# A change to a kernel

A Trainium2 kernel in raw Bass. Each change is traced through the code before it is run; then its result is given, and at the end why.

## The inputs

The reference program's inputs, by name, type and shape:

~~~text
x: float32 [128, 512]
src: int32 [2176]
dst: int32 [2176]
L0_gnn_W: float32 [8, 512, 64]
L0_gnn_a: float32 [8, 128, 1]
L0_ffn_r_w1: float32 [512, 128]
L0_ffn_r_b1: float32 [128]
L0_ffn_r_w2: float32 [128, 3]
L0_ffn_r_b2: float32 [3]
L0_ffn_wq0: float32 [512, 512]
L0_ffn_wk0: float32 [512, 512]
L0_ffn_wv0: float32 [512, 512]
L0_ffn_wo0: float32 [512, 512]
L0_ffn_wq1: float32 [512, 512]
L0_ffn_wk1: float32 [512, 256]
L0_ffn_wv1: float32 [512, 256]
L0_ffn_wo1: float32 [512, 512]
L0_ffn_wq2: float32 [512, 512]
L0_ffn_wk2: float32 [512, 64]
L0_ffn_wv2: float32 [512, 64]
L0_ffn_wo2: float32 [512, 512]
L1_gnn_norm1_g: float32 [512]
L1_gnn_norm1_b: float32 [512]
L1_gnn_norm2_g: float32 [512]
L1_gnn_norm2_b: float32 [512]
L1_gnn_W_conv: float32 [512, 512]
L1_gnn_b_conv: float32 [512]
L1_gnn_Wq: float32 [512, 512]
L1_gnn_Wk: float32 [512, 512]
L1_gnn_Wv: float32 [512, 512]
L1_gnn_Wo: float32 [512, 512]
L1_gnn_proj: float32 [256, 64]
L1_ffn_w_q: float32 [512, 512]
L1_ffn_keys: float32 [8, 256, 2, 32]
L1_ffn_weight_down_embed: float32 [2048, 512]
L1_ffn_weight_up_embed: float32 [2048, 512]
L2_gnn_virt_h: float32 [1, 512]
L2_gnn_virt_edge_index: int32 [2, 1]
L2_gnn_Wq: float32 [512, 512]
L2_gnn_Wk: float32 [512, 512]
L2_gnn_Wv: float32 [512, 512]
L2_gnn_bn_gamma: float32 [512]
L2_gnn_bn_beta: float32 [512]
L2_ffn_gate_Wk: float32 [512, 512]
L2_ffn_gate_bk: float32 [512]
L2_ffn_expert_queries: float32 [8, 512]
L2_ffn_Wqkv: float32 [8, 1536, 512]
L2_ffn_bqkv: float32 [8, 1536]
L2_ffn_Wo: float32 [8, 512, 512]
L2_ffn_bo: float32 [8, 512]
L2_ffn_g1: float32 [8, 512]
L2_ffn_be1: float32 [8, 512]
L2_ffn_W1: float32 [8, 64, 512]
L2_ffn_bf1: float32 [8, 64]
L2_ffn_W2: float32 [8, 512, 64]
L2_ffn_bf2: float32 [8, 512]
L2_ffn_g2: float32 [8, 512]
L2_ffn_be2: float32 [8, 512]
L3_gnn_W1: float32 [512, 512]
L3_gnn_b1: float32 [512]
L3_gnn_W2: float32 [512, 512]
L3_gnn_b2: float32 [512]
L3_gnn_W3: float32 [512, 512]
L3_gnn_b3: float32 [512]
L3_ffn_router_w: float32 [512, 8]
L3_ffn_router_b: float32 [8]
L3_ffn_Wi: float32 [8, 512, 2048]
L3_ffn_Wh: float32 [8, 512, 2048]
L3_ffn_b: float32 [8, 2048]
L3_ffn_Wo: float32 [8, 512, 512]
L3_ffn_bo: float32 [8, 512]
~~~

## The kernel

This version passes the check below. Parts that the changes do not touch are left out, as marked.

~~~python
from contextlib import ExitStack
import concourse.bass as bass
from concourse import mybir
F32 = mybir.dt.float32
BF16 = mybir.dt.bfloat16
I32 = mybir.dt.int32
U32 = mybir.dt.uint32
ALU = mybir.AluOpType
ACT = mybir.ActivationFunctionType
AX = mybir.AxisListType
P = 128
D = 512
CH = D // P
H = 8
DH = D // H
EDGES_PER_PARTITION = 2176 // P
EPS = 1e-5
SUBLAYERS = 8
PERF_N = 64
# ... lines 20 to 31 left out
DENSE_USED = {
    "l0_W": ("gqa_k_projected", 1),
    "perf_wq": ("perf_qk_projected", 1), "perf_wk": ("perf_qk_projected", 1), "perf_wv": ("perf_v_projected", 1),
    "conv": ("conv_h_projected", 1), "perf_wo": ("perf_o_projected", 2),
# ... lines 36 to 40 left out
DENSE = list(DENSE_USED)
SLOTS = 6
STEPS = {
    "gat_tensor_steps": [("gat_ht_projected", 2), ("gat_s_projected", 1), ("edges_counted", 1), ("gat_scored", 2),
# ... lines 45 to 51 left out
    "route_vector_steps": [("route_rows_ready", 1), ("route_mean_ready", 1), ("route_hidden_ready", 1), ("route_logits_ready", 1),
                           ("route_selected", 1), ("gcn_deg_ready", 1), ("adjacency_ready", 2), ("mean_sd_ready", 1),
                           ("gcn_sd_ready", 1)],
    "gqa_tensor_steps": [("gqa_q_projected", 1), ("gqa_k_projected", 1), ("gqa_scored", 2), ("gqa_v_projected", 1),
                         ("gqa_prob_transposed", 2), ("gqa_attended", 1)],
    "gqa_vector_steps": [("gqa_wq_copied", 4), ("gqa_k_ready", 1), ("gqa_max_ready", 2), ("gqa_prob_ready", 2),
# ... lines 58 to 73 stand in the diff
                          ("gate_scored", 1), ("gated_transposed", 1), ("be2_shared", 1)],
    "exph_vector_steps": [("exph_k_ready", 1), ("exph_clipped", 2), ("exph_weights_ready", 2), ("exph_h_ready", 1),
                          ("gate_max_ready", 1), ("gated_ready", 1), ("gated_t_ready", 1)],
    "exph_scalar_steps": [("exph_q_ready", 1), ("exph_exp_ready", 2), ("exph_v_ready", 1),
# ... lines 78 to 101 left out
def build(nc, A, out):
    ctx = ExitStack()
    signals = {}
    def sig(name):
        name = STEP_BASE.get(name, (name, 0))[0]
        if name not in signals:
            signals[name] = ctx.enter_context(nc.semaphore(name))
        return signals[name]
    def at(name, value):
        return sig(name), STEP_BASE.get(name, (name, 0))[1] + value
    with ctx:
        def sb(name, shape, dt=F32):
            return ctx.enter_context(nc.sbuf_tensor(name, shape, dt))
        ps = ctx.enter_context(nc.psum_tensor("ps", [P, 8, 512], F32))
        dense = sb("dense", [P, SLOTS, CH * D])
        ew = sb("ew", [P, 2, 4 * CH * D])
# ... lines 118 to 139 left out
        ident = sb("ident", [P, P])
        iota_i = sb("iota_i", [P, P], I32)
        iota_f = sb("iota_f", [P, P])
        minus_half = sb("minus_half", [P, CH])
        ones = sb("ones", [P, P])
        src_i = sb("src_i", [P, EDGES_PER_PARTITION], I32)
# ... lines 146 to 152 stand in the diff
        gcn_sd = sb("gcn_sd", [P, P])
        mean_ds = sb("mean_ds", [P, P])
        gcn_ds = sb("gcn_ds", [P, P])
        mean_col = sb("mean_col", [P, 1])
# ... lines 157 to 160 left out
        y_t = sb("y_t", [P, CH, P])
        z_t = sb("z_t", [P, CH, P])
        acc = sb("acc", [P, D])
        qk_t = sb("qk_t", [P, 2 * CH, P])
        v = sb("v", [P, H * (DH + 1)])
        prob_store = sb("prob_store", [P, 4 * 4 * (DH + 1)])
        prob = prob_store[:, 0:H * P].rearrange("p (h n) -> p h n", h=H)
        prob_t = sb("prob_t", [P, H, P])
        ctxv = sb("ctxv", [P, D])
# ... lines 170 to 172 left out
        x1_t = sb("x1_t", [P, CH, P])
# ... lines 174 to 194 left out
        r_hcol = sb("r_hcol", [P, 1])
        r_p = sb("r_p", [1, 8])
        r_top = sb("r_top", [1, 8])
        selected = sb("selected", [1, 8], U32)
# ... lines 199 to 205 stand in the diff
        best = sb("best", [P, 4, TOPK])
        negbest = sb("negbest", [P, 4])
        picksum = sb("picksum", [P, H])
        pickinv = sb("pickinv", [P, H])
# ... lines 210 to 216 left out
        ew_slots = ew[:].rearrange("p u (k n) -> p (u k) n", k=4)
        gqa_wq_all = ew_slots[:, 0:3, :]
        gqa_wk_all = ew_slots[:].rearrange("p (k b) n -> p k b n", b=2)[:, 1:4, 1, :]
        gqa_wv, gqa_wo = (ew_slots[:, k, :].rearrange("p (c n) -> p c n", c=CH) for k in (4, 6))
        gqa_wq, gqa_wk = (tile.rearrange("p (m c n) -> p m c n", m=CH, c=CH) for tile in (big[:], dense[:, 0, :]))
        def l2_wqk(u):
            return ew[:, u, 0:2 * CH * D].rearrange("p (c n) -> p c n", c=CH)
        def l2_wv(u):
            return ew[:, u, 2 * CH * D:3 * CH * D].rearrange("p (c n) -> p c n", c=CH)
        def wo_of(u):
            return ew[:, u, 3 * CH * D:4 * CH * D].rearrange("p (c n) -> p c n", c=CH)
        def l3_rows(slot):
            return ew[:, slot // 4, slot % 4 * CH * D:(slot % 4 + 1) * CH * D] if slot < 8 else dense[:, slot - 8, :]
        def l3_w(n, j):
            return [l3_rows(slots[j]).rearrange("p (c n) -> p c n", c=CH) for slots in LSTM_SLOTS[n]]
        landed, so_far = {}, [0] * SLOTS
        for n, name in enumerate(DENSE):
            so_far[n % SLOTS] += 32 if name == "peer_tables" else 16
            landed[name] = so_far[n % SLOTS]
        def slot(name):
            return dense[:, DENSE.index(name) % SLOTS, :]
        def matrix(name, n=D):
# ... lines 239 to 248 stand in the diff
        peer_work, peer_work2 = (tile[:, :].rearrange("p (b n) -> p b n", b=2) for tile in (t1, h2))
        wide = big[:, :].rearrange("p (a n) -> p a n", a=2)
        kv_sb = prob_store[:, :].rearrange("p (b n) -> p b n", b=4)
        peer_all, peer_exp, peer_rest, peer_pick = (
            tile.rearrange("p (b n) -> p b n", b=4) for tile in (
                big[:, 0:4 * PICKS], big[:, 4 * PICKS:8 * PICKS], prob_t[:].rearrange("p h n -> p (h n)"),
                prob_store[:, 0:4 * PICKS]))
        h_t = (ctx_t, x1_t)
# ... lines 257 to 262 left out
        gathered_t = {2: z_t[:], 3: qk_t[:, 0:CH, :], 4: z_t[:]}
        routed_h = {2: x1, 3: h2, 4: x1}
        routed_out = {2: ctxv[:], 3: qk_t[:, CH:2 * CH, :].rearrange("p c n -> p (c n)"), 4: ctxv[:]}
        order = sb("order", [P, E], U32)
        def bank(b):
            return ps[:, b, :]
        def bank_heads(b):
            return ps[:, b, :].rearrange("p (h d) -> p h d", h=H)
        def ctx_half(copy, a):
            r = slice(DH * a, DH * a + DH)
            pt = ps[r, a, 0:CH * PERF_N].rearrange("p (c n) -> p c n", c=CH)
            copy(x1_t[r, :, 0:PERF_N], pt)
            return copy(x1_t[r, :, PERF_N:P], pt[:, :, PERF_N - 1:PERF_N].broadcast_to([DH, CH, P - PERF_N]))
# ... lines 276 to 279 left out
        def _(sp):
            def load_dense(name):
                n = DENSE.index(name)
                if n >= SLOTS:
                    done, value = DENSE_USED[DENSE[n - SLOTS]]
                    sp.wait_ge(*at(done, value))
                s = sig(f"dense_landed{n % SLOTS}")
                if name == "peer_tables":
                    sp.dma_start(peer_down, A["peer_down"][:, :, 0:PICKS]).then_inc(s, 16)
                    sp.dma_start(peer_up, A["peer_up"][0:PICKS, :].rearrange("(c p) n -> p c n", p=P)).then_inc(s, 16)
                elif name == "l0_W":
                    sp.dma_start(slot(name)[:, 0:CH * D // 2], A[name][:, 0:CH * D // 2]) \
                        .then_inc(sig("gat_w_first_landed"), 16)
                    sp.dma_start(slot(name)[:, CH * D // 2:], A[name][:, CH * D // 2:]).then_inc(s, 16)
                else:
                    sp.dma_start(slot(name), A[name].rearrange("p c n -> p (c n)")).then_inc(s, 16)
            def load_l2(e, u):
                sp.dma_start(l2_wqk(u), A["l2_wqk"][e]).then_inc(sig(f"l2_wqk_landed{u}"), 16)
                sp.dma_start(l2_wv(u), A["l2_wv"][e]).then_inc(sig(f"l2_wv_landed{u}"), 16)
                sp.dma_start(wo_of(u), A["l2_wo"][e]).then_inc(sig(f"l2_wo_landed{u}"), 16)
                sp.dma_start(ew1[:, u], A["l2_w1"][e]).then_inc(sig(f"l2_small_landed{u}"), 16)
                sp.dma_start(ew2[:, u], A["l2_w2"][e]).then_inc(sig(f"l2_small_landed{u}"), 16)
            def load_l2_rows(e, u):
                sp.dma_start(erows[:, u], A["l2_rows"][e].rearrange("(a r) n -> a r n", a=1)
                             .broadcast_to([P, 5, D])).then_inc(sig(f"l2_rows_landed{u}"), 16)
            def load_lstm(e, j, slot):
                sp.dma_start(l3_rows(slot), A["l3_w"][e][j]).then_inc(sig(f"l3_landed{slot}"), 16)
            def load_biases(e, u, rows):
                sp.dma_start(erows[rows, u, 0:3, :], A["l3_brow"][e].rearrange("(a r) n -> a r n", a=1)
                             .broadcast_to([rows.stop - rows.start, 3, D])).then_inc(sig(f"l3_biases_landed{u}"), 16)
# ... lines 310 to 340 stand in the diff
            load_l2(0, 0)
            load_dense(DENSE[SLOTS + 1])
            load_l2(1, 1)
            for name in DENSE[SLOTS + 2:]:
                load_dense(name)
            def reload_wqk(n):
                sp.wait_ge(*at("l2_qk_projected", n * 2 - 2))
                sp.dma_start(l2_wqk(n % 2), A["l2_wqk"][n]).then_inc(sig(f"l2_wqk_landed{n % 2}"), 16)
            def reload_wv(n):
                sp.wait_ge(*at("l2_v_projected", n - 1))
                sp.dma_start(l2_wv(n % 2), A["l2_wv"][n]).then_inc(sig(f"l2_wv_landed{n % 2}"), 16)
# ... lines 352 to 354 left out
            for n in range(2, E):
                u = n % 2
                sp.wait_ge(*at("l2_o_projected", n * 2 - 2))
                sp.dma_start(wo_of(u), A["l2_wo"][n]).then_inc(sig(f"l2_wo_landed{u}"), 16)
# ... lines 359 to 361 left out
                sp.dma_start(ew1[:, u], A["l2_w1"][n]).then_inc(sig(f"l2_small_landed{u}"), 16)
                sp.dma_start(ew2[:, u], A["l2_w2"][n]).then_inc(sig(f"l2_small_landed{u}"), 16)
# ... lines 364 to 378 left out
            low, high, whole = slice(0, DH), slice(DH, P), slice(0, P)
            def expert_of_rank(r):
                return sp.value_load(order[0:1, r:r + 1], min_val=0, max_val=E - 1)
# ... lines 382 to 441 left out
        def _(pool):
            pool.memset(ident[:], 0.0).then_inc(sig("pool_cleared"), 1)
            pool.memset(gat_r[:], 0.0).then_inc(sig("pool_cleared"), 1)
            pool.memset(minus_half[:], -0.5).then_inc(sig("const_ready"), 1)
            pool.memset(ones[:], 1.0).then_inc(sig("const_ready"), 1)
            pool.iota(iota_i[:], pattern=[[1, P]], base=0, channel_multiplier=0).then_inc(sig("iota_ready"), 1)
            pool.wait_ge(*at("pool_cleared", 2))
            pool.affine_select(out=ident[:], in_=ident[:], compare_op=ALU.not_equal, fill=1.0, base=0,
# ... lines 450 to 462 left out
                pool.wait_ge(*at("bn_var_ready", k + 1))
                pool.tensor_tensor(bn_rstd[:], bn_mv[:, :, 1], minus_half[:], ALU.pow).then_inc(sig("bn_rstd_ready"), 1)
            layer_norm_rstd(0)
# ... lines 466 to 473 stand in the diff
            layer_norm_rstd(3)
            def pair_sums(k):
                for h in (2 * k, 2 * k + 1):
# ... lines 477 to 484 left out
            def diagonal(k):
# ... lines 486 to 488 left out
                pool.tensor_scalar(x1_t[:, 0, :], ident[:], pickinv[:, 2 * k:2 * k + 1], None, ALU.mult) \
# ... lines 490 to 524 left out
            pool.affine_select(out=upper, in_=ones[:], compare_op=ALU.is_gt, fill=0.0, base=0,
# ... lines 526 to 530 left out
        def _(act):
            for tile, name in ((src_i[:], "src"), (dst_i[:], "dst")):
                act.dma_start(tile, A[name]).then_inc(sig("edges_landed"), 16)
            act.preload_act_table(ACT.Exp)
            def layer_norm_t(k):
                for half in range(2):
                    act.wait_ge(*at("y_transposed", 2 * k + half + 1))
                    last = nc.scalar.copy(y_t[:, 2 * half:2 * half + 2, :].rearrange("p c n -> p (c n)"),
                                          ps[:, 7 - half, 0:2 * P])
                last.then_inc(sig("y_t_ready"), 1)
            def exps(scores_max, done, n, scale, halves=range(2)):
                for a in halves:
                    act.wait_ge(*at(scores_max, n * 2 + (a + 1)))
                    for g in range(4):
                        s = 4 * a + g
                        last = nc.scalar.activation(prob[:, s, :], ps[:, 3 + a, g * P:(g + 1) * P], ACT.Exp,
# ... lines 547 to 549 left out
            for half in range(2):
                act.wait_ge(*at("gat_ht_projected", half + 1))
                nc.scalar.copy(qk_t[:, 2 * half:2 * half + 2, :].rearrange("p c n -> p (c n)"), ps[:, half, 0:2 * P]) \
                    .then_inc(sig("gat_ht_ready"), 1)
            for h in range(H):
                if h % 4 == 0:
                    act.wait_ge(*at("gat_max_ready", h // 4 + 1))
                nc.scalar.activation(prob[:, h, :], prob[:, h, :], ACT.Exp, bias=nmax[:, h:h + 1],
                                     accum_out=rsum[:, h:h + 1]).then_inc(sig("gat_prob_ready"), 1)
            act.wait_ge(*at("gat_prob_transposed", 2))
            nc.scalar.copy(prob_t[:, 4:8, :].rearrange("p h n -> p (h n)"), bank(6)).then_inc(sig("gat_prob_t_ready1"), 1)
            act.wait_ge(*at("gat_out_ready", 1))
            nc.scalar.activation(t1[:], ctxv[:], ACT.Exp, bias=small[:, 0:1], accum_out=small[:, 1:2]) \
# ... lines 563 to 567 left out
            act.wait_ge(*at("gqa_wk_landed", 48))
            act.wait_ge(*at("route_selected", 1))
            variant = act.value_load(selected[0:1, 0:1], min_val=0, max_val=2)
            for m in range(CH):
                nc.scalar.copy(gqa_wk[:, m].rearrange("p c n -> p (c n)"),
                               gqa_wk_all[:, bass.ds(variant, 1), m * CH * P:(m + 1) * CH * P]
                               .rearrange("p k n -> p (k n)")).then_inc(sig("gqa_wk_copied"), 1)
            act.wait_ge(*at("gqa_q_projected", 1))
            nc.scalar.copy(qk_t[:, 0:CH, :].rearrange("p c n -> p (c n)"), bank(0)).then_inc(sig("gqa_q_ready"), 1)
            exps("gqa_max_ready", "gqa_exps_ready", 0, DH ** -0.5)
            act.wait_ge(*at("gqa_prob_transposed", 2))
            nc.scalar.copy(prob_t[:, 4:8, :].rearrange("p h n -> p (h n)"), bank(7)).then_inc(sig("gqa_prob_t_ready1"), 1)
# ... lines 580 to 591 stand in the diff
                r = slice(DH * a, DH * a + DH)
                last = nc.scalar.copy(pair_v[r, :, a, 0:DH],
                                      ps[r, 1, :].rearrange("p (g a d) -> p g a d", g=4, a=2)[:, :, a, :])
            last.then_inc(sig("perf_v_ready"), 1)
            for w in (1, 0):
# ... lines 597 to 601 left out
                last.then_inc(sig("perf_exp_ready"), 1)
            act.wait_ge(*at("conv_h_projected", 1))
            nc.scalar.copy(ctxv[:], bank(3)).then_inc(sig("conv_h_ready"), 1)
            act.wait_ge(*at("perf_kv_done", 1))
            for k in (1, 3):
                nc.scalar.copy(kv_sb[:, k, :], ps[:, KV_BANKS[k], 0:4 * (DH + 1)]).then_inc(sig("perf_kv_ready_act"), 1)
            act.wait_ge(*at("perf_q_transposed", 1))
            nc.scalar.copy(prob_t[:, 4:8, :].rearrange("p h n -> p (h n)"), bank(5)).then_inc(sig("perf_q_t_ready1"), 1)
# ... lines 610 to 615 left out
            ctx_half(nc.scalar.copy, 1).then_inc(sig("perf_ctx_t_ready1"), 1)
            layer_norm_t(3)
            act.wait_ge(*at("peer_q_projected", 2))
            nc.scalar.mul(qk_t[:, 2:4, :].rearrange("p c n -> p (c n)"), ps[:, 5, 0:2 * P], (1.0 + EPS) ** -0.5) \
# ... lines 620 to 622 left out
            nc.scalar.activation(x1_t[:, 2:4, :].rearrange("p c n -> p (c n)"), ps[:, 5, 0:2 * P],
                                 ACT.Gelu_apprx_tanh).then_inc(sig("peer_gelu_ready"), 1)
            act.preload_act_table(ACT.Exp)
            def diagonal(k):
# ... lines 627 to 629 left out
                nc.scalar.mul(x1_t[:, 1, :], ident[:], pickinv[:, 2 * k + 1:2 * k + 2]).then_inc(sig("peer_diag_ready1"), 1)
            for k in range(H // 2):
# ... lines 632 to 635 left out
                if k == 2:
                    act.wait_ge(*at("gate_folded", 1))
                    nc.scalar.copy(ctxv[0:E, :], ps[0:E, 0, :]).then_inc(sig("gate_fold_ready"), 1)
# ... lines 639 to 647 left out
            nc.scalar.copy(qk_t[:, 0:CH, :].rearrange("p c n -> p (c n)"), bank(0)).then_inc(sig("exph_q_ready"), 1)
# ... lines 649 to 653 left out
            nc.scalar.copy(heads_v[:, :, 0:DH], bank_heads(2)).then_inc(sig("exph_v_ready"), 1)
# ... lines 655 to 661 left out
            def prob_t_copy(n):
                act.wait_ge(*at("l2_prob_transposed", n * 2 + 2))
                nc.scalar.copy(prob_t[:, 4:8, :].rearrange("p h n -> p (h n)"), bank(6)).then_inc(sig("l2_prob_t_ready1"), 1)
            def expert_act(n, b, has_next, has_second):
                act.wait_ge(*at("l2_attended", n + 1))
                nc.scalar.copy(ctx_t[:].rearrange("p c n -> p (c n)"), bank(b)).then_inc(sig("l2_ctx_t_ready"), 1)
# ... lines 668 to 673 left out
                nc.scalar.copy(x1_t[:].rearrange("p c n -> p (c n)"), bank(7)).then_inc(sig("l2_x1_t_ready"), 1)
# ... lines 675 to 680 left out
                nc.scalar.activation(h2[:], bank(7), ACT.Gelu).then_inc(sig("l2_h2_ready"), 1)
# ... lines 682 to 697 left out
            for k in range(3):
                act.wait_ge(*at("gcn_h_projected", 2 * k + 1))
                nc.scalar.copy(ctxv[:, 0:D // 2], ps[:, 0, 0:D // 2]).then_inc(sig("gcn_h_ready0"), 1)
# ... lines 701 to 727 left out
            def gathered_copy(n):
                act.wait_ge(*at("l3_gathered", routed_before(n) + 1))
                nc.scalar.copy(gathered_t[n].rearrange("p c n -> p (c n)"), bank(5)).then_inc(sig("l3_gathered_t_ready"), 1)
            def routed_h_copy(n):
                act.wait_ge(*at("l3_h_transposed", routed_before(n) + 1))
                nc.scalar.copy(h_t[n % 2][:].rearrange("p c n -> p (c n)"), bank(6)).then_inc(sig("l3_h_t_ready"), 1)
# ... lines 734 to 766 left out
        def _(pe):
            def weights(name):
                pe.wait_ge(*at(f"dense_landed{DENSE.index(name) % SLOTS}", landed[name]))
# ... lines 770 to 779 left out
            def project_term(b, in_t, w, c):
                return pe.matmul(bank(b), in_t[:, c, :], w[:, c, :], start=(c == 0), stop=(c == CH - 1))
            def project(b, in_t, w):
                for c in range(CH):
                    last = project_term(b, in_t, w, c)
                return last
            def project_t(b, in_t, w, chunks=CH, first=0, n=P):
                for m in range(chunks):
                    for c in range(CH):
                        last = pe.matmul(ps[:, b, m * n:(m + 1) * n], w[:, c, (first + m) * P:(first + m + 1) * P],
                                         in_t[:, c, 0:n], start=(c == 0), stop=(c == CH - 1))
                return last
# ... lines 792 to 813 left out
            def residual_first(banks, updated):
                pe.wait_ge(*at("x_updated", updated))
                for half, b in enumerate(banks):
                    pe.matmul(ps[:, b, 0:D // 2], ident[:], x[:, half * D // 2:(half + 1) * D // 2], start=True, stop=False)
            def residual_project(banks, in_t, w, chunks):
                for half, b in enumerate(banks):
# ... lines 820 to 823 left out
            def residual_quarters(banks, updated):
                pe.wait_ge(*at("x_updated", updated))
                for c, b in enumerate(banks):
                    pe.matmul(ps[:, b, 0:P], ident[:], x[:, c * P:(c + 1) * P], start=True, stop=False)
            def residual_transposed(banks, first):
                for c, b in enumerate(banks):
                    pe.wait_ge(*at("bn_out_ready", first + c + 1))
                    pe.matmul(ps[:, b, 0:P], z_t[:, c, :], ident[:], start=False, stop=True) \
                        .then_inc(sig("residual_summed"), 1)
            def transpose_rows(b, rows):
                for c in range(CH):
                    last = pe.transpose(ps[:, b, c * P:(c + 1) * P], rows[:, c * P:(c + 1) * P], ident[:])
                return last
# ... lines 837 to 842 left out
            for m in range(CH):
                if m == 2:
                    weights("l0_W")
                for c in range(CH):
                    last = pe.matmul(ps[:, m // 2, m % 2 * P:(m % 2 + 1) * P], gat_w[:, m, c, :], y_t[:, c, :],
# ... lines 848 to 851 left out
            for c in range(CH):
                if c % 2 == 0:
                    pe.wait_ge(*at("gat_ht_ready", c // 2 + 1))
                last = pe.matmul(ps[0:F2, 2, 0:P], attn_a[:, c, :], qk_t[:, c, :], start=(c == 0), stop=(c == CH - 1))
# ... lines 856 to 862 stand in the diff
                pe.wait_ge(*at("gat_lr_ready", 2 + a))
                pe.matmul(ps[:, 3 + a, :], gat_l[:], gat_r[:, 4 * a:4 * a + 4, :], start=True, stop=True) \
                    .then_inc(sig("gat_scored"), 1)
            for c in range(CH):
                last = pe.matmul(bank(0).rearrange("p (m n) -> p m n", m=CH), y_t[:, c, :], gat_w[:, :, c, :],
# ... lines 868 to 871 left out
            for h in range(H):
                if h >= 4:
                    pe.wait_ge(*at("gat_prob_ready", h + 1))
                last = pe.transpose(ps[:, 5 + h // 4, h % 4 * P:(h % 4 + 1) * P], prob[:, h, :], ident[:])
# ... lines 876 to 901 left out
            pe.transpose(ps[:, 5, 0:P], cnt_sd[:], ident[:]).then_inc(sig("counts_transposed"), 1)
            keep_clock(1, times=9)
            pe.wait_ge(*at("y_t_ready", 2))
            def project_copied(b, w, copied):
                for m in range(CH):
                    pe.wait_ge(*at(copied, m + 1))
                    for c in range(CH):
                        last = pe.matmul(ps[:, b, m * P:(m + 1) * P], w[:, m, c, :], y_t[:, c, :],
                                         start=(c == 0), stop=(c == CH - 1))
                return last
            project_copied(0, gqa_wq, "gqa_wq_copied").then_inc(sig("gqa_q_projected"), 1)
            pe.wait_ge(*at("adjacency_ready", 2))
            pe.transpose(ps[:, 6, 0:P], mean_ds[:], ident[:])
            pe.transpose(ps[:, 6, P:2 * P], gcn_ds[:], ident[:]).then_inc(sig("adjacency_transposed"), 1)
            project_copied(1, gqa_wk, "gqa_wk_copied").then_inc(sig("gqa_k_projected"), 1)
            pe.wait_ge(*at("gqa_wv_landed", 16))
            project_term(2, y_t, gqa_wv, 0)
# ... lines 919 to 921 left out
            for c in range(1, CH):
                last = project_term(2, y_t, gqa_wv, c)
# ... lines 924 to 929 left out
            attend(4, "gqa_prob_t_ready0", "gqa_prob_t_ready1", 0).then_inc(sig("gqa_attended"), 1)
            residual_first((2, 3), 1)
            pe.wait_ge(*at("gqa_ctx_t_ready", 1))
            pe.wait_ge(*at("gqa_wo_landed", 16))
            residual_project((2, 3), ctx_t, gqa_wo, CH)
            keep_clock(7, times=7)
            layer_norm_transpose(2)
# ... lines 937 to 983 stand in the diff
            for m in range(2):
                for g in range(4):
                    last = pe.matmul(ps[:, KV_BANKS[2 * m + g // 2], g % 2 * pair:(g % 2 + 1) * pair],
# ... lines 987 to 990 left out
            for g in range(4):
                for m in range(2):
                    s = 2 * g + m
                    last = pe.transpose(ps[:, 4 + s // 4, s % 4 * P:(s % 4 + 1) * P],
                                        wide[:, 0, g * PERF_M + m * P:g * PERF_M + (m + 1) * P], ident[:])
            last.then_inc(sig("perf_q_transposed"), 1)
            pe.wait_ge(*at("conv_h_ready", 1))
            pe.wait_ge(*at("mean_sd_ready", 1))
            for c in range(CH):
                last = pe.matmul(ps[:, 3, c * P:(c + 1) * P], ctxv[:, c * P:(c + 1) * P], mean_sd[:],
# ... lines 1001 to 1003 left out
            pe.wait_ge(*at("perf_kv_ready_act", 2))
# ... lines 1005 to 1014 left out
            for a in range(2):
                r = slice(DH * a, DH * a + DH)
                for g in range(4):
                    last = pe.matmul(ps[r, a, g * PERF_N:(g + 1) * PERF_N], ctxv[r, g * DH:(g + 1) * DH], ident[r, r],
# ... lines 1019 to 1023 left out
            weights("perf_wo")
            for half in range(2):
                project_t(3 + 2 * half, x1_t, matrix("perf_wo"), chunks=2, first=2 * half) \
# ... lines 1027 to 1035 left out
            project_t(0, y_t, matrix("peer_wq"), chunks=2).then_inc(sig("peer_q_projected"), 1)
            project_t(5, y_t, matrix("peer_wq"), chunks=2, first=2).then_inc(sig("peer_q_projected"), 1)
            pe.wait_ge(*at("peer_q_ready", 1))
            pe.wait_ge(*at("late_params_landed", 160))
            for r in range(4):
                rows = slice(32 * r, 32 * r + 32)
# ... lines 1042 to 1086 left out
            project_t(0, y_t, matrix("exph_wq")).then_inc(sig("exph_q_projected"), 1)
            weights("exph_wk")
            project_t(1, y_t, matrix("exph_wk")).then_inc(sig("exph_k_projected"), 1)
# ... lines 1090 to 1111 left out
            transpose_rows(0, ctxv).then_inc(sig("exph_h_transposed"), 1)
# ... lines 1113 to 1171 left out
            def expert_h2(n, u):
                pe.wait_ge(*at("l2_h1_ready", n + 1))
                pe.matmul(bank(7), h1_t[:], ew2[:, u, :], start=True, stop=True).then_inc(sig("l2_h2_projected"), 1)
# ... lines 1175 to 1208 left out
            pe.transpose(ps[0:E, 7, 0:P], gated[:], ident[:]).then_inc(sig("gated_transposed"), 1)
            expert_v(0, (2, 3))
            pe.wait_ge(*at("gated_t_ready", 1))
            pe.matmul(bank(7), gated_t[:], be2[:], start=True, stop=True).then_inc(sig("be2_shared"), 1)
# ... lines 1213 to 1349 left out
            pe.transpose(ps[0:E, 5, 0:P], gated[:], ident[:]).then_inc(sig("lstm_gated_transposed"), 1)
            lstm_gates(0, (2,))
            pe.wait_ge(*at("lstm_gated_t_ready", 1))
            pe.matmul(bank(7), gated_t[:], lstm_bo[:], start=True, stop=True).then_inc(sig("lstm_bo_shared"), 1)
# ... lines 1354 to 1380 left out
        def _(dve):
# ... lines 1382 to 1392 left out
            def layer_norm_routed(k):
# ... lines 1394 to 1398 left out
                dve.tensor_scalar(t1[:], x[:], ln_mv[:, 0:1], None, ALU.subtract).then_inc(sig("route_rows_ready"), 1)
# ... lines 1400 to 1426 left out
            def batch_norm(k, in_t, gamma, beta):
# ... lines 1428 to 1438 left out
                dve.tensor_tensor(bn_shift[:], cols[:, beta, :], bn_shift[:], ALU.subtract)
                settle()
                for c in range(CH):
                    dve.tensor_scalar(z_t[:, c, :], in_t[:, c, :], bn_scale[:, c:c + 1], bn_shift[:, c:c + 1],
                                      ALU.mult, ALU.add).then_inc(sig("bn_out_ready"), 1)
            def maxima(scored, done, n, scale):
                for a in range(2):
                    s = slice(4 * a, 4 * a + 4)
                    dve.wait_ge(*at(scored, n * 2 + (a + 1)))
                    dve.tensor_reduce(nmax[:, s], bank_chunks(3 + a), AX.X, ALU.max, negate=True)
                    settle()
                    dve.tensor_scalar(nmax_s[:, s], nmax[:, s], scale, None, ALU.mult).then_inc(sig(done), 1)
            def normalise(exps_done, done, n, halves=range(2)):
                for a in halves:
                    s = slice(4 * a, 4 * a + 4)
# ... lines 1454 to 1456 left out
                    dve.tensor_tensor(prob[:, s, :], prob[:, s, :], rinv[:, s].unsqueeze(2).broadcast_to([P, 4, P]),
# ... lines 1458 to 1469 left out
            layer_norm(0)
            dve.wait_ge(*at("edges_landed", 32))
            dve.wait_ge(*at("iota_ready", 1))
            dve.tensor_copy(src_f[:], src_i[:])
# ... lines 1474 to 1481 stand in the diff
            dve.wait_ge(*at("gat_s_projected", 1))
            dve.tensor_copy(gat_l[0:H], ps[0:H, 2, 0:P]).then_inc(sig("gat_lr_ready"), 1)
            dve.wait_ge(*at("gat_r_ready", 2))
            for a in range(2):
# ... lines 1486 to 1488 left out
            dve.wait_ge(*at("edges_counted", 1))
            dve.wait_ge(*at("const_ready", 3))
            dve.tensor_copy(cnt_sd[:], ps[:, 5, 0:P]).then_inc(sig("counts_ready"), 1)
            dve.tensor_tensor(gat_cap[:], ps[:, 5, 0:P], ident[:], ALU.add)
# ... lines 1493 to 1497 left out
            for a in range(2):
                s = slice(4 * a, 4 * a + 4)
                dve.wait_ge(*at("gat_scored", a + 1))
                dve.tensor_tensor(prob[:, s, :], bank_chunks(3 + a), gat_cap[:].unsqueeze(1).broadcast_to([P, 4, P]),
                                  ALU.min)
                settle()
                dve.scalar_tensor_tensor(prob[:, s, :], prob[:, s, :], 0.2, prob[:, s, :], ALU.mult, ALU.max)
                settle()
                dve.tensor_reduce(nmax[:, s], prob[:, s, :], AX.X, ALU.max, negate=True).then_inc(sig("gat_max_ready"), 1)
            dve.wait_ge(*at("gat_h_projected", 1))
            dve.tensor_copy(v[:, 0:D], bank(0)).then_inc(sig("gat_h_ready"), 1)
            dve.wait_ge(*at("gat_prob_transposed", 1))
            dve.tensor_copy(prob_t[:, 0:4, :].rearrange("p h n -> p (h n)"), bank(5)).then_inc(sig("gat_prob_t_ready0"), 1)
# ... lines 1511 to 1514 left out
            dve.tensor_tensor(ctxv[:].rearrange("p (h d) -> p h d", h=H), bank_heads(0),
                              rinv[:].unsqueeze(2).broadcast_to([P, H, DH]), ALU.mult)
            settle()
            dve.tensor_reduce(small[:, 0:1], ctxv[:], AX.X, ALU.max, negate=True).then_inc(sig("gat_out_ready"), 1)
# ... lines 1519 to 1532 left out
            dve.tensor_reduce(small[0:1, 0:1], r_p[0:1, 0:3], AX.X, ALU.max, negate=True) \
# ... lines 1534 to 1541 left out
            dve.max_index(selected[:], r_top[:], r_p[0:1, :]).then_inc(sig("route_selected"), 1)
            dve.wait_ge(*at("gqa_wq_landed", 48))
            dve.wait_ge(*at("route_selected", 1))
            variant = dve.value_load(selected[0:1, 0:1], min_val=0, max_val=2)
            for m in range(CH):
                dve.tensor_copy(gqa_wq[:, m].rearrange("p c n -> p (c n)"),
                                gqa_wq_all[:, bass.ds(variant, 1), m * CH * P:(m + 1) * CH * P]
                                .rearrange("p k n -> p (k n)")).then_inc(sig("gqa_wq_copied"), 1)
            dve.wait_ge(*at("counts_transposed", 1))
            dve.tensor_reduce(deg_col[:], ps[:, 5, 0:P], AX.X, ALU.add)
            dve.tensor_tensor(gcn_ds[:], ps[:, 5, 0:P], ident[:], ALU.add)
# ... lines 1553 to 1565 left out
            dve.tensor_copy(qk_t[:, CH:, :].rearrange("p c n -> p (c n)"), bank(1)).then_inc(sig("gqa_k_ready"), 1)
# ... lines 1567 to 1569 left out
            dve.tensor_copy(v[:, 0:D], bank(2)).then_inc(sig("gqa_v_ready"), 1)
            dve.wait_ge(*at("gqa_prob_transposed", 1))
            dve.tensor_copy(prob_t[:, 0:4, :].rearrange("p h n -> p (h n)"), bank(5)).then_inc(sig("gqa_prob_t_ready0"), 1)
            dve.wait_ge(*at("gqa_attended", 1))
            dve.memset(v[:], 0.0)
            settle()
            for a in range(2):
# ... lines 1577 to 1598 stand in the diff
            dve.wait_ge(*at("perf_k_products", 1))
            row_maxima(small[:, 4:8], 1)
            dve.wait_ge(*at("perf_kmax_transposed", 1))
            dve.tensor_reduce(perf_k2[:], ps[0:4, 2, P:2 * P].rearrange("g (a n) -> g a n", a=2), AX.X, ALU.max)
            settle()
            dve.tensor_copy(perf_r[:], perf_k2[:].unsqueeze(2).broadcast_to([4, 2, PERF_N])) \
                .then_inc(sig("perf_kmax_rows_ready"), 1)
# ... lines 1606 to 1612 stand in the diff
            settle()
            dve.scalar_tensor_tensor(small[:, 16:20], ps[:, 0, 0:4], -0.5, small[:, 8:12], ALU.mult, ALU.subtract) \
                .then_inc(sig("perf_bias_ready0"), 1)
            for w in (1, 0):
                dve.wait_ge(*at("perf_exp_ready", 2 - w))
# ... lines 1618 to 1623 left out
            dve.tensor_copy(prob_t[:, 0:4, :].rearrange("p h n -> p (h n)"), bank(4)).then_inc(sig("perf_q_t_ready0"), 1)
            dve.wait_ge(*at("conv_t_ready", 1))
            dve.tensor_tensor(ctx_t[:], ctx_t[:], y_t[:], ALU.add)
            dve.wait_ge(*at("perf_attended", 1))
            halves = [slice(DH * a, DH * a + DH) for a in range(2)]
            num = [ps[r, 4:8:3, 0:4 * (DH + 1)].rearrange("p b (g a e) -> p b g a e", g=2, a=2)[:, :, :, a, :]
                   for a, r in enumerate(halves)]
            for a, r in enumerate(halves):
# ... lines 1632 to 1636 left out
            for a, r in enumerate(halves):
                last = dve.tensor_tensor(
                    ctxv[r, 0:4 * DH].rearrange("p (b g d) -> p b g d", b=2, g=2), num[a][:, :, :, 0:DH],
# ... lines 1640 to 1651 left out
            dve.tensor_scalar(qk_t[:, 0:2, :].rearrange("p c n -> p (c n)"), ps[:, 0, 0:2 * P], (1.0 + EPS) ** -0.5, None,
# ... lines 1653 to 1715 left out
            dve.tensor_copy(qk_t[:, CH:, :].rearrange("p c n -> p (c n)"), bank(1)).then_inc(sig("exph_k_ready"), 1)
# ... lines 1717 to 1755 left out
            def v_bias(n, u, it):
                dve.wait_ge(*at(f"l2_rows_landed{u}", it * 16 + 16))
                dve.wait_ge(*at("l2_v_projected", n + 1))
                dve.tensor_tensor(v[:, 0:D], bank(2), erows[:, u, BV, :], ALU.add).then_inc(sig("l2_v_ready"), 1)
# ... lines 1760 to 1767 left out
            def prob_t_copy(n):
                dve.wait_ge(*at("l2_prob_transposed", n * 2 + 1))
                dve.tensor_copy(prob_t[:, 0:4, :].rearrange("p h n -> p (h n)"), bank(5)).then_inc(sig("l2_prob_t_ready0"), 1)
# ... lines 1771 to 1840 left out
            dve.tensor_tensor(acc[:], x[:], bank(7), ALU.add).then_inc(sig("l2_h2_ready"), 1)
# ... lines 1842 to 1850 left out
            for k in range(3):
                dve.wait_ge(*at("gcn_h_projected", 2 * k + 2))
                dve.tensor_copy(ctxv[:, D // 2:], ps[:, 2, 0:D // 2]).then_inc(sig("gcn_h_ready1"), 1)
# ... lines 1854 to 1913 left out
            def lstm_hidden(n):
                rows = routed_h[n][:] if n in routed_h else h_t[n % 2][:].rearrange("p c n -> p (c n)")
# ... lines 1916 to 1932 left out
            def routed_out_copy(n):
# ... lines 1934 to 1936 left out
                dve.tensor_copy(routed_out[n], bank(3 + n % 2)).then_inc(sig("l3_expert_added"), 1)
# ... lines 1938 to 1950 left out
            dve.tensor_tensor(acc[:], x[:], bank(7), ALU.add).then_inc(sig("lstm_bo_added"), 1)
# ... lines 1952 to 2061 left out
~~~

## The check

Each version is built for the chip and then run in the instruction-level simulator with its race detector on. The run must end, and the outputs must be finite and agree with the reference within bounds. A version can fail by a data race, a semaphore race, a deadlock, NaN or inf, wrong values, a read of memory that it has not written, or a refusal by the build. The simulator fills memory that was never written with NaN and refuses most reads of bytes that still belong to an earlier tile.

## Change 1, to the kernel above

~~~diff
--- before.py
+++ after.py
@@ -58,16 +58,15 @@
                          ("gqa_v_ready", 1), ("gqa_prob_t_ready0", 1)],
     "gqa_scalar_steps": [("gqa_wk_copied", 4), ("gqa_q_ready", 1), ("gqa_exps_ready", 2), ("gqa_prob_t_ready1", 1),
                          ("gqa_ctx_t_ready", 1)],
-    "gps_tensor_steps": [("perf_qk_projected", 1), ("perf_qk_transposed", 1), ("perf_v_projected", 1), ("perf_k_products", 1),
-                         ("perf_q_products", 1), ("perf_diag_summed", 1), ("perf_kmax_transposed", 1),
-                         ("perf_kmax_spread", 1), ("conv_h_projected", 1),
+    "gps_tensor_steps": [("perf_qk_projected", 1), ("perf_v_projected", 1), ("perf_k_products", 1), ("perf_diag_summed", 1),
+                         ("perf_kmax_transposed", 1), ("perf_q_products", 1), ("perf_kmax_spread", 1), ("conv_h_projected", 1),
                          ("perf_kv_done", 1), ("perf_q_transposed", 1), ("conv_mixed", 1), ("perf_attended", 1),
                          ("perf_ctx_transposed", 1), ("perf_o_projected", 2)],
-    "gps_vector_steps": [("perf_rows_ready", 1), ("perf_sq_ready", 1), ("perf_t_ready", 2),
+    "gps_vector_steps": [("perf_rows_ready", 1), ("perf_t_scaled", 2), ("perf_t_ready", 1), ("perf_sq_ready", 1),
                          ("perf_kmax_ready", 1), ("perf_kmax_rows_ready", 1), ("perf_bias_ready1", 1),
                          ("perf_qmax_ready", 1), ("perf_bias_ready0", 1), ("perf_features_ready", 2),
                          ("perf_kv_ready", 2), ("perf_q_t_ready0", 1), ("perf_ctx_ready", 1), ("perf_ctx_t_ready0", 1)],
-    "gps_scalar_steps": [("perf_qk_ready", 1), ("perf_t_ready_act", 2), ("perf_v_ready", 1), ("perf_exp_ready", 2), ("conv_h_ready", 1), ("perf_kv_ready_act", 2),
+    "gps_scalar_steps": [("perf_v_ready", 1), ("perf_exp_ready", 2), ("conv_h_ready", 1), ("perf_kv_ready_act", 2),
                          ("perf_q_t_ready1", 1), ("conv_t_ready", 1), ("perf_ctx_t_ready1", 1)],
     "exph_tensor_steps": [("exph_q_projected", 1), ("exph_k_projected", 1), ("exph_scored", 2), ("exph_v_projected", 1),
                           ("exph_attended", 1), ("exph_h_transposed", 1),
@@ -146,7 +145,8 @@
         dst_i = sb("dst_i", [P, EDGES_PER_PARTITION], I32)
         src_f = sb("src_f", [P, EDGES_PER_PARTITION])
         dst_f = sb("dst_f", [P, EDGES_PER_PARTITION])
-        one_hot = ew[:, 1, 0:EDGES_PER_PARTITION * P].bitcast(BF16).rearrange("p (a t n) -> p a t n", a=2, n=P)
+        src_hot, dst_hot = (ew[:, 1, k * CH * D:k * CH * D + EDGES_PER_PARTITION * P // 2].bitcast(BF16)
+                            .rearrange("p (t n) -> p t n", n=P) for k in (0, 2))
         cnt_sd = sb("cnt_sd", [P, P])
         gat_cap = sb("gat_cap", [P, P])
         mean_sd = sb("mean_sd", [P, P])
@@ -199,7 +199,6 @@
         small = sb("small", [P, 32])
         perf_r = sb("perf_r", [4, 2, PERF_N])
         perf_k2 = sb("perf_k2", [4, 2])
-        perf_sums = sb("perf_sums", [P, H])
         topv = sb("topv", [P, 4, TOPK])
         topi = sb("topi", [P, 4, TOPK], U32)
         topif = sb("topif", [P, 4, TOPK])
@@ -239,10 +238,6 @@
             return slot(name)[:, 0:CH * n].rearrange("p (c n) -> p c n", c=CH)
         peer_down = slot("peer_tables")[:, 0:CH * PICKS].rearrange("p (c n) -> p c n", c=CH)
         peer_up = slot("peer_tables")[:, CH * PICKS:CH * PICKS + 2 * D].rearrange("p (c n) -> p c n", c=2)
-        def perf_block(w, a):
-            r = slice(DH * a, DH * a + DH)
-            return (qk_t[r, CH * w:CH * w + CH, PERF_N * a:PERF_N * (a + 1)],
-                    ps[r, 3, :].rearrange("p (g w n) -> p g w n", g=CH, w=2)[:, :, w, :])
         heads_v = v[:, :].rearrange("p (h e) -> p h e", h=H)
         pair_v = v[:, :].rearrange("p (g a e) -> p g a e", g=4, a=2)
         hd = ctxv[:, :].rearrange("p (g a d) -> p g a d", g=4, a=2)
@@ -310,31 +305,31 @@
             sp.dma_start(x[:], A["x"]).then_inc(sig("x_landed"), 16)
             load_dense("l0_W")
             sp.dma_start(attn_a, A["gat_a"]).then_inc(sig("gat_a_landed"), 16)
-            for name in DENSE[1:SLOTS]:
-                load_dense(name)
+            for n in range(3):
+                sp.dma_start(gqa_wq_all[:, n, :], A["gqa_wq"][n]).then_inc(sig("gqa_wq_landed"), 16)
             for tile, name in ((r_w1[:], "r_w1"), (r_w2[:], "r_w2"), (r_b1[:], "r_b1")):
                 sp.dma_start(tile, A[name]).then_inc(sig("router_landed"), 16)
             sp.dma_start(r_b2[:], A["r_b2"]).then_inc(sig("router_landed"), 16)
             for n in range(3):
-                sp.dma_start(gqa_wq_all[:, n, :], A["gqa_wq"][n]).then_inc(sig("gqa_wq_landed"), 16)
+                sp.dma_start(gqa_wk_all[:, n, :], A["gqa_wk"][n]).then_inc(sig("gqa_wk_landed"), 16)
+            for name in DENSE[1:SLOTS]:
+                load_dense(name)
             sp.dma_start(cols[:], A["cols"]).then_inc(sig("params_landed"), 16)
             sp.dma_start(proj_t[0:DH], A["proj_t"]).then_inc(sig("params_landed"), 16)
             sp.dma_start(proj_t[DH:P], A["proj_t"]).then_inc(sig("params_landed"), 16)
+            sp.wait_ge(*at("edges_counted", 1))
+            sp.wait_ge(*at("route_selected", 1))
+            variant = sp.value_load(selected[0:1, 0:1], min_val=0, max_val=2)
+            for tile, name in ((gqa_wv, "wv"), (gqa_wo, "wo")):
+                sp.dma_start(tile.rearrange("p c n -> p (c n)"), A[f"gqa_{name}"][variant]) \
+                    .then_inc(sig(f"gqa_{name}_landed"), 16)
             for tile, name in ((keys_t[:], "keys_t"), (bqk[:], "bqk"), (bf1[:], "bf1"), (eq_t[:], "eq_t"),
                                (be2[:], "be2"), (router_w[:], "router_w"), (lstm_b[:], "lstm_b"),
                                (lstm_bo[:], "lstm_bo")):
                 sp.dma_start(tile, A[name][0] if name == "keys_t" else A[name]).then_inc(sig("late_params_landed"), 16)
             sp.dma_start(gcn_b3[:], A["gcn_b3"].broadcast_to([P, D])).then_inc(sig("late_params_landed"), 16)
             sp.dma_start(router_b[:], A["router_b"].broadcast_to([P, E])).then_inc(sig("late_params_landed"), 16)
-            sp.wait_ge(*at("edges_counted", 1))
-            for n in range(3):
-                sp.dma_start(gqa_wk_all[:, n, :], A["gqa_wk"][n]).then_inc(sig("gqa_wk_landed"), 16)
             load_l2_rows(0, 0)
-            sp.wait_ge(*at("route_selected", 1))
-            variant = sp.value_load(selected[0:1, 0:1], min_val=0, max_val=2)
-            for tile, name in ((gqa_wv, "wv"), (gqa_wo, "wo")):
-                sp.dma_start(tile.rearrange("p c n -> p (c n)"), A[f"gqa_{name}"][variant]) \
-                    .then_inc(sig(f"gqa_{name}_landed"), 16)
             load_l2_rows(1, 1)
             load_dense(DENSE[SLOTS])
             sp.wait_ge(*at("residual_summed", 2))
@@ -466,8 +461,6 @@
             layer_norm_rstd(1)
             pool.wait_ge(*at("gcn_deg_ready", 1))
             pool.tensor_tensor(dis_col[:], deg_col[:], minus_half[:, 0:1], ALU.pow).then_inc(sig("gcn_dis_ready"), 1)
-            pool.wait_ge(*at("gqa_attended", 1))
-            pool.memset(qk_t[:], 0.0).then_inc(sig("perf_blocks_cleared"), 1)
             layer_norm_rstd(2)
             batch_norm_rstd(0)
             batch_norm_rstd(1)
@@ -580,12 +573,6 @@
             act.wait_ge(*at("gqa_attended", 1))
             nc.scalar.copy(ctx_t[:].rearrange("p c n -> p (c n)"), bank(4)).then_inc(sig("gqa_ctx_t_ready"), 1)
             layer_norm_t(2)
-            act.wait_ge(*at("perf_qk_projected", 1))
-            nc.scalar.mul(ctxv[:], bank(0), DH ** -0.25).then_inc(sig("perf_qk_ready"), 1)
-            act.wait_ge(*at("perf_blocks_cleared", 1))
-            act.wait_ge(*at("perf_qk_transposed", 1))
-            for w in (1, 0):
-                nc.scalar.copy(*perf_block(w, 0)).then_inc(sig("perf_t_ready_act"), 1)
             act.wait_ge(*at("perf_v_projected", 1))
             act.wait_ge(*at("v_cleared", 1))
             for a in range(2):
@@ -856,7 +843,7 @@
             last.then_inc(sig("gat_s_projected"), 1)
             pe.wait_ge(*at("one_hot_ready", 2))
             for t in range(EDGES_PER_PARTITION):
-                last = pe.matmul(ps[:, 5, 0:P], one_hot[:, 0, t, :], one_hot[:, 1, t, :],
+                last = pe.matmul(ps[:, 5, 0:P], src_hot[:, t, :], dst_hot[:, t, :],
                                  start=(t == 0), stop=(t == EDGES_PER_PARTITION - 1))
             last.then_inc(sig("edges_counted"), 1)
             for a in range(2):
@@ -937,47 +924,33 @@
             pe.wait_ge(*at("y_t_ready", 3))
             pe.wait_ge(*at("x_updated", 2))
             weights("perf_wq")
+            project_t(0, y_t, matrix("perf_wq"))
             weights("perf_wk")
-            for c in range(CH):
-                for w, name in enumerate(("perf_wq", "perf_wk")):
-                    last = pe.matmul(ps[DH * w:DH * w + DH, 0, :], y_t[:, c, 0:PERF_N], matrix(name)[:, c, :],
-                                     start=(c == 0), stop=(c == CH - 1))
-            last.then_inc(sig("perf_qk_projected"), 1)
+            project_t(3, y_t, matrix("perf_wk")).then_inc(sig("perf_qk_projected"), 1)
             pe.wait_ge(*at("perf_rows_ready", 1))
             weights("perf_wv")
-            project_term(1, x1_t, matrix("perf_wv"), 0)
-            project_term(1, x1_t, matrix("perf_wv"), 1)
-            pe.wait_ge(*at("perf_qk_ready", 1))
-            transpose_rows(3, ctxv).then_inc(sig("perf_qk_transposed"), 1)
-            project_term(1, x1_t, matrix("perf_wv"), 2)
-            project_term(1, x1_t, matrix("perf_wv"), 3).then_inc(sig("perf_v_projected"), 1)
+            project(1, x1_t, matrix("perf_wv")).then_inc(sig("perf_v_projected"), 1)
+            pe.wait_ge(*at("perf_t_ready", 1))
             pe.wait_ge(*at("params_landed", 48))
             def performer_products(w):
-                pe.wait_ge(*at("perf_t_ready", 2 - w))
-                pe.wait_ge(*at("perf_t_ready_act", 2 - w))
                 for g in range(4):
                     last = pe.matmul(ps[:, 4 + 2 * w + g // 2, (g % 2) * PERF_M:(g % 2 + 1) * PERF_M],
                                      qk_t[:, 4 * w + g, :], proj_t[:], start=True, stop=True)
                 last.then_inc(sig("perf_k_products" if w else "perf_q_products"), 1)
             performer_products(1)
-            performer_products(0)
-            for w in range(2):
-                rows = slice(DH * w, DH * w + DH)
-                for a in range(2):
-                    last = pe.matmul(ps[DH * a:DH * a + DH, 2 * w, 0:4], ident[rows, rows],
-                                     perf_sums[rows, :].rearrange("p (g a) -> p a g", a=2)[:, a, :], start=True, stop=True)
+            pe.wait_ge(*at("perf_sq_ready", 1))
+            for s in range(8):
+                last = pe.matmul(ps[:, 0, s:s + 1], prob[:, s, :], ones[:, 0:1], start=True, stop=True)
             last.then_inc(sig("perf_diag_summed"), 1)
-            pe.wait_ge(*at("bn_out_ready", CH))
-            weights("conv")
-            project_term(3, z_t, matrix("conv"), 0)
             pe.wait_ge(*at("perf_kmax_ready", 1))
             pe.transpose(ps[0:4, 2, P:2 * P], small[:, 4:8], ident[:]).then_inc(sig("perf_kmax_transposed"), 1)
-            project_term(3, z_t, matrix("conv"), 1)
+            performer_products(0)
             pe.wait_ge(*at("perf_kmax_rows_ready", 1))
             pe.matmul(ps[:, 2, 2 * P:2 * P + 4], perf_r[:].rearrange("g a n -> g (a n)"), ident[0:4, 0:4],
                       start=True, stop=True).then_inc(sig("perf_kmax_spread"), 1)
-            project_term(3, z_t, matrix("conv"), 2)
-            project_term(3, z_t, matrix("conv"), 3).then_inc(sig("conv_h_projected"), 1)
+            pe.wait_ge(*at("bn_out_ready", CH))
+            weights("conv")
+            project(3, z_t, matrix("conv")).then_inc(sig("conv_h_projected"), 1)
             pe.wait_ge(*at("perf_features_ready", 1))
             pe.wait_ge(*at("perf_v_ready", 1))
             pair = 2 * (DH + 1)
@@ -1474,8 +1447,8 @@
             dve.tensor_copy(dst_f[:], dst_i[:])
             dve.tensor_copy(iota_f[:], iota_i[:])
             settle()
-            for k, ends in enumerate((src_f, dst_f)):
-                dve.tensor_tensor(one_hot[:, k, :, :],
+            for hot, ends in ((src_hot, src_f), (dst_hot, dst_f)):
+                dve.tensor_tensor(hot,
                                   iota_f[:].unsqueeze(1).broadcast_to([P, EDGES_PER_PARTITION, P]),
                                   ends[:].unsqueeze(2).broadcast_to([P, EDGES_PER_PARTITION, P]),
                                   ALU.is_equal).then_inc(sig("one_hot_ready"), 1)
@@ -1577,22 +1550,24 @@
                 last = dve.memset(pair_v[DH * a:DH * a + DH, :, a, DH:DH + 1], 1.0)
             last.then_inc(sig("v_cleared"), 1)
             residual_norm(2, 0, residual_halves((2, 3)), residual_halves((2, 3)))
+            dve.memset(qk_t[:], 0.0)
             dve.wait_ge(*at("y_t_ready", 3))
             dve.tensor_copy(x1_t[:].rearrange("p c (a n) -> p c a n", a=2),
                             y_t[:, :, 0:PERF_N].unsqueeze(2).broadcast_to([P, CH, 2, PERF_N])).then_inc(sig("perf_rows_ready"), 1)
             dve.wait_ge(*at("params_landed", 48))
             node_statistics(y_t)
             batch_norm(0, y_t, N1G, N1B)
-            dve.wait_ge(*at("perf_qk_ready", 1))
-            squares = prob_store[:, 0:D]
-            dve.tensor_tensor(squares, ctxv[:], ctxv[:], ALU.mult)
-            settle()
-            dve.tensor_reduce(perf_sums[:], squares.rearrange("p (h d) -> p h d", h=H), AX.X, ALU.add) \
-                .then_inc(sig("perf_sq_ready"), 1)
-            dve.wait_ge(*at("perf_blocks_cleared", 1))
-            dve.wait_ge(*at("perf_qk_transposed", 1))
-            for w in (1, 0):
-                dve.tensor_copy(*perf_block(w, 1)).then_inc(sig("perf_t_ready"), 1)
+            dve.wait_ge(*at("perf_qk_projected", 1))
+            for a in range(2):
+                r = slice(DH * a, DH * a + DH)
+                for w in range(2):
+                    last = dve.tensor_scalar(qk_t[r, CH * w:CH * w + CH, PERF_N * a:PERF_N * (a + 1)],
+                                             ps[r, 3 * w, :].rearrange("p (s n) -> p s n", s=CH)[:, :, 0:PERF_N],
+                                             DH ** -0.25, None, ALU.mult)
+                last.then_inc(sig("perf_t_scaled"), 1)
+            settle()
+            dve.memset(small[:, 3:4], 0.0).then_inc(sig("perf_t_ready"), 1)
+            dve.tensor_tensor(prob[:], qk_t[:], qk_t[:], ALU.mult).then_inc(sig("perf_sq_ready"), 1)
             def row_maxima(out, w):
                 dve.tensor_reduce(out, ps[:, 4 + 2 * w:6 + 2 * w, :].rearrange("p b (g m) -> p (b g) m", m=PERF_M),
                                   AX.X, ALU.max).then_inc(sig("perf_kmax_ready" if w else "perf_qmax_ready"), 1)
@@ -1606,7 +1581,7 @@
             dve.wait_ge(*at("perf_kmax_spread", 1))
             dve.tensor_copy(small[:, 12:16], ps[:, 2, 2 * P:2 * P + 4])
             settle()
-            dve.scalar_tensor_tensor(small[:, 20:24], ps[:, 2, 0:4], -0.5, small[:, 12:16], ALU.mult, ALU.subtract) \
+            dve.scalar_tensor_tensor(small[:, 20:24], ps[:, 0, 4:8], -0.5, small[:, 12:16], ALU.mult, ALU.subtract) \
                 .then_inc(sig("perf_bias_ready1"), 1)
             dve.wait_ge(*at("perf_q_products", 1))
             row_maxima(small[:, 8:12], 0)
~~~

### Trace

**Step 1. The hunks in order.**
- Step tables: the tensor, vector and scalar `gps_*` lists change, the first two in their order too. `perf_qk_transposed`, `perf_qk_ready` and `perf_t_ready_act` go, and `perf_t_scaled` comes.
- `one_hot` becomes `src_hot` and `dst_hot`, views into `ew[:, 1]`.
- `perf_sums` and `perf_block` are removed.
- SP queue: `gqa_wq` and `gqa_wk` loads move early, and the late parameters move behind the `route_selected` wait.
- Pool: the wait on `gqa_attended`, the memset of `qk_t` and `perf_blocks_cleared` go.
- ACT: the scaled copy to `ctxv` and the block copies go.
- PE: edge matmul operands change. Performer q and k are projected transposed into banks 0 and 3, squares are summed into bank 0, and conv is undivided.
- DVE: one-hot writes change. It gains a memset of `qk_t`, four scaled copies, a memset of `small[:, 3:4]` and squares into `prob`. The k bias reads `ps[:, 0, 4:8]`.

**Step 2. Do the increments follow the lists?** Each name is a base plus a count on one semaphore.
- PE code: qk 1, v 2, k_products 3, diag 4, kmax_transposed 5, q_products 6, kmax_spread 7, conv 8. The new list reads the same.
- DVE code: rows 1, `perf_t_scaled` 2 and 3 (one per `a`), `perf_t_ready` 4, `perf_sq_ready` 5, then kmax 6, kmax_rows 7, bias1 8, qmax 9, bias0 10. This matches.
- ACT starts at `perf_v_ready` 1, followed by the two exps. This matches.
- `perf_t_scaled` has no printed waiter and only counts.

**Step 3. Do the one-hot views clash with the early `gqa_wk` loads?** `ew_slots` has eight slots of 2048 words, and `ew[:, 1]` begins at slot 4. `src_hot` takes words 0 to 1087 of slot 4. `dst_hot` starts at `2 * CH * D` = 4096, which is slot 6, and takes 1088 words. Bitcast to BF16, 1088 words give 2176 = 17 × 128 elements, so the shape is [P, 17, 128]. `gqa_wk_all` takes k = 1..3, b = 1, hence slots 3, 5 and 7. `gqa_wq_all` is slots 0 to 2. All are disjoint from 4 and 6. The old array held 4352 BF16 elements, 2176 words, and spilled into slot 5, which explains the old wait. `gqa_wv` and `gqa_wo` (slots 4 and 6) still follow `sp.wait_ge(*at("edges_counted", 1))`, so the PE reads are over. The definition of `attn_a` is left out, so its place cannot be checked.

**Step 4. Can ACT now overwrite `l0_W` too soon?** It writes `gqa_wk` over `dense[:, 0, :]`, which holds the GAT weights. It still waits on `route_selected`, which DVE raises after its wait on `gat_h_projected`. That orders the last GAT weight read. The landing counts are 3 × 16 = 48 for wq and for wk.

**Step 5. Does SP block on something that needs a later load?** `route_selected` needs x, the edges, `l0_W`, `gat_a` and the router tiles, all issued before the wait. `router_landed` is still four DMAs. Late parameters are 8 + 2 = 10 DMAs, 160, matching PE's printed wait in the peer layer, long after routing. `load_l2(0, 0)` still follows `residual_summed` 2. `load_l2(1, 1)` follows `DENSE[7]`, whose predecessor in slot 1 appears to be a performer weight. The full `DENSE` order is left out.

**Step 6. Banks 0 and 3 at the new projections.** `project_t(0, ...)` writes four 128-column groups, each closed before the next starts, so a later start clearing written-bits harms nothing. `project_t(3, ...)` does the same. Bank 0's `gqa_q` reader was ACT, ahead of the scoring matmuls. Bank 3 held the residual read by `residual_norm(2, ...)`. PE waits `y_t_ready` 3 and `x_updated` 2 first, and `y_t` 3 needs the finished norm. Both readers are done.

**Step 7. `qk_t` without the Pool memset.** DVE runs `dve.memset(qk_t[:], 0.0)` after its own wait on `gqa_attended` 1, so PE's scoring reads are over. Is the later overwrite on the same engine ordered? `batch_norm` lies between, and it contains `settle()` and depends on Pool's rstd. Copies:
- a=0, w=0: `qk_t[0:64, 0:4, 0:64]` from bank 0.
- a=0, w=1: `qk_t[0:64, 4:8, 0:64]` from bank 3.
- a=1: partitions 64 to 127, columns 64 to 127.

Source view [64, 4, 64] equals destination. Output partition p of chunk m is feature 128m + p, thus head 2m + a. Nodes 0 to 63 are chosen, and unwritten blocks stay zero. The scale `DH ** -0.25` applies to both.

**Step 8. Is `perf_t_ready` a real completion?** The Trainium skill's VectorE page warns that its DRAIN does not make a read after write safe. Here `settle()` stands between the copies and `dve.memset(small[:, 3:4], 0.0).then_inc(...)`. Its definition is left out, but as used it waits for prior DVE work. PE and the squaring instruction therefore see complete `qk_t`. Who else touches `small[:, 3:4]`? The printed performer columns are 4 to 23, and columns 0 and 1 belong to earlier softmaxes. Nothing printed conflicts.

**Step 9. The squares.** `prob` is [P, 8, 128], as is `qk_t`, and both inputs start at partition 0. PE's gqa transposes of `prob` precede `gqa_attended`. PE waits `perf_sq_ready`, then `prob[:, s, :]` against `ones[:, 0:1]` gives one column per s. Row (a, n) sums only its own head's 64 squares, since the other half is zero. Pool wrote `ones` before `const_ready`, on which DVE waited earlier, so the order reaches PE. DVE's reads of bank 0 finished before `perf_t_ready`. Columns 0 to 3 are q and 4 to 7 are k. The biases read `ps[:, 0, 4:8]` for k and `ps[:, 0, 0:4]` for q, so each finds its own sums.

**Step 10. Does the k bias wait for those sums?** It waits `perf_kmax_spread`, count 7, above `perf_diag_summed`, 4, on the same PE semaphore. The Trainium skill's TensorE page says matmuls complete in program order.

**Step 11. Banks and cycles afterwards.** K products write banks 6 and 7, whose ACT reads ended by `y_t_ready` 3. Q products write 4 and 5 after the `gqa_ctx` copy. DVE reads 6 and 7, then 2. The bank 2 transpose waits `perf_kmax_ready`, and the spread waits `perf_kmax_rows_ready`, which follows DVE's read. Conv writes bank 3 behind `perf_t_ready`. DVE's `batch_norm` needs no later PE step, so `bn_out_ready` cannot form a cycle.

**Step 12. Removed producers.** No printed wait on `perf_qk_ready`, `perf_blocks_cleared`, `perf_qk_transposed` or `perf_t_ready_act` survives. `ctxv` is next written by ACT after `conv_h_projected`, and `v` still after `v_cleared`. `prob_store` is reused as `kv_sb` only after `perf_kv_done`, later than PE's square sums.

**Step 13. Weighing.** No fault has surfaced. The riskiest new access is the `gqa_wk` DMA running beside the edge one-hots, closed by `for k in (0, 2)` placing them in slots 4 and 6. Next is bank 0 reused for the sums, closed by PE's waits on `perf_t_ready` and `perf_sq_ready`. Hidden aliases of `ew` remain the residual doubt. The forecast is a pass.

Verdict before the run: it passes the check (chance of passing: 86 in 100).

### Result

The version passed the check. It also gave the right result on a Trainium2 chip.

## Why change 1 passed

A near version failed with a data race:

~~~text
RaceCondition: Single-core race (core 0)
WRITE(ew) without proper synchronization with prior op WRITE(ew) that updates gqa_wk_landed to 32, but this WRITE only waited on gqa_wk_landed >= 0. The prior op is SDMA packets on HWDGE queue of SP (qSPDynamicHW) engines 0,1,2,3,4,5,6,7,8,9,10,11,12,13,14,15 (#12 on engine 0).
Prior Instruction I-64 :  SP DMACopy out=[dt.float32@ew_set+10240:[[16384, 128], [1, 2048]]] in=[dt.float32@in_gqa_wk_set+262144:[[2048, 128], [1, 2048]]] queue=qSPDynamicHW mode=Copy oob_is_err=True cce_op=AluOpType.bypass single_packet=False ant_dge_precooked=True  update:S[gqa_wk_landed]+=16
[cut]
~~~

From that version to this one:

~~~diff
--- before.py
+++ after.py
@@ -146,5 +146,6 @@
         src_f = sb("src_f", [P, EDGES_PER_PARTITION])
         dst_f = sb("dst_f", [P, EDGES_PER_PARTITION])
-        one_hot = ew[:, 1, 0:EDGES_PER_PARTITION * P].bitcast(BF16).rearrange("p (a t n) -> p a t n", a=2, n=P)
+        src_hot, dst_hot = (ew[:, 1, k * CH * D:k * CH * D + EDGES_PER_PARTITION * P // 2].bitcast(BF16)
+                            .rearrange("p (t n) -> p t n", n=P) for k in (0, 2))
         cnt_sd = sb("cnt_sd", [P, P])
         gat_cap = sb("gat_cap", [P, P])
@@ -843,5 +844,5 @@
             pe.wait_ge(*at("one_hot_ready", 2))
             for t in range(EDGES_PER_PARTITION):
-                last = pe.matmul(ps[:, 5, 0:P], one_hot[:, 0, t, :], one_hot[:, 1, t, :],
+                last = pe.matmul(ps[:, 5, 0:P], src_hot[:, t, :], dst_hot[:, t, :],
                                  start=(t == 0), stop=(t == EDGES_PER_PARTITION - 1))
             last.then_inc(sig("edges_counted"), 1)
@@ -1447,6 +1448,6 @@
             dve.tensor_copy(iota_f[:], iota_i[:])
             settle()
-            for k, ends in enumerate((src_f, dst_f)):
-                dve.tensor_tensor(one_hot[:, k, :, :],
+            for hot, ends in ((src_hot, src_f), (dst_hot, dst_f)):
+                dve.tensor_tensor(hot,
                                   iota_f[:].unsqueeze(1).broadcast_to([P, EDGES_PER_PARTITION, P]),
                                   ends[:].unsqueeze(2).broadcast_to([P, EDGES_PER_PARTITION, P]),
~~~

The easiest place to break is `ew[:, 1]`. The early `gqa_wk` DMAs and DVE's one-hot writes now have no wait between them, since the loads no longer follow `sp.wait_ge(*at("edges_counted", 1))`. Only disjoint bytes keep them safe. A slot is `CH * D` = 2048 words. `gqa_wk_all` takes slots 3, 5 and 7. `for k in (0, 2)` starts the two one-hots at the bases of slots 4 and 6, and each fills 1088 words.

The near version keeps one array of 2176 words from slot 4. Its second half covers words 9280 to 10367 of `ew`. The message names I-64, the `gqa_wk` load at `ew_set+10240`, source offset 262144 (variant 1), 2048 words: slot 5. The overlap is 128 words, 10240 to 10367. The later write is cut from the message; it is likely DVE's `one_hot[:, 1, :, :]`, which waited on `gqa_wk_landed >= 0`. The starting kernel has the same array, but there the `edges_counted` wait came before these loads.

The deciding rule comes from the message: a DMA's write and an engine's write to the same bytes need proper synchronization, such as a wait, between them. The Trainium skill's overview also calls unsynchronised access to the same memory a hazard.

The trace in hindsight. Step 3 decided it: it computed the old spill into slot 5 and placed the new views in slots 4 and 6. Steps 3 and 5 left the place of `attn_a` and the full `DENSE` order open. For slot 1 the printed table already gives `perf_wq`, released by `perf_qk_projected`. Steps 7 and 8 relied on the body of `batch_norm`, which is partly left out, and on that of `settle()`, which is wholly left out, and step 4 on partly omitted GAT weight reads. The simulator pass settles these for its checker, including hidden aliases of `ew`; the separate chip run gave the right result.

To carry over. When a DMA load is moved ahead of the wait that protected a shared buffer, compute the word ranges of the load and of every scratch view in that buffer, including a view's spill past its slot.
